# Transformer layer: channel gating, softcapped attention, shared and routed experts

A Trainium2 kernel in raw Bass, and a series of changes to it. Each change is traced through the code, then its result is given.

The kernel runs five hand-written engine streams in one block and orders them with counting semaphores. The first phase loads eight batches into `T`, forms per-channel mean, variance and maximum on Vector, averages means and variances over channel groups with PE, finds a median by counted narrowing and turns it into the coefficients `coefA` and `coefB`. Each batch then passes through layer norm, attention with tanh-capped scores, an output projection and a second norm, with a ring of three PSUM banks carrying projections and transposes. Shared and routed experts follow, with weights and activations split into high and low parts so that three matmuls stand for one product. `dve_step`, counted by the `Steps` object `n`, orders Vector instructions that depend on one another.

## The inputs

The reference program's inputs, by name, type and shape:

~~~text
x: float32 [8, 512, 16, 16]
L0_conv_cfc_w: float32 [512, 3]
L0_conv_bn_w: float32 [512]
L0_conv_bn_b: float32 [512]
L1_attn_w_q: float32 [512, 512]
L1_attn_w_k: float32 [512, 512]
L1_attn_w_v: float32 [512, 512]
L1_attn_w_o: float32 [512, 512]
L1_ffn_gate_w: float32 [8, 512]
L1_ffn_wg: float32 [8, 512, 256]
L1_ffn_wu: float32 [8, 512, 256]
L1_ffn_wd: float32 [8, 256, 512]
L1_ffn_sg: float32 [512, 512]
L1_ffn_su: float32 [512, 512]
L1_ffn_sd: float32 [512, 512]
~~~

## The kernel

This version passes the check below. Parts that the changes do not touch are left out, as marked.

~~~python
from contextlib import ExitStack
import numpy as np
import concourse.bass as bass
from concourse import mybir
B, C, S = 8, 512, 256
NH, D = 16, 32
E, I = 8, 256
IS = 512
P = 128
CB = C // P
TT = S // P
NT = B * TT
GN_CH = C // 32
UK = 3
UP = CB * UK
MED_N = C * UK
CNT = 17
ROUNDS = (7, 9)
RANGE = 128.0
NPAIR = NH // 2
HC = P // D
NTILES = (2 * B * S + E * (P - 1)) // P
TILE_COLS = NTILES + NTILES % 2
PAIRS = 4
BIG = 1e9
SOFTCAP = 30.0
EPS = 1e-5
fp32 = mybir.dt.float32
fp32r = mybir.dt.float32r
fp16 = mybir.dt.float16
i32 = mybir.dt.int32
u32 = mybir.dt.uint32
ALU = mybir.AluOpType
ACT = mybir.ActivationFunctionType
AX = mybir.AxisListType
RING = 3
STEP = ["XN0", "XN1", "X2T0", "X2T1", "GT", "Q0", "K0", "Q1", "K1", "V0", "V1", "YT0", "YT1", "OP0", "OP1"]
GATE_ITEMS = ["X2T0", "X2T1", "GT"]
PARTS = {
# ... lines 40 to 55 left out
class Steps:
    def __init__(self):
        self.n = 0
        self.base = 0
    def up(self):
        self.n += 1
        return self.value()
    def value(self):
        return self.n + self.base
    def enter(self, turn, per):
        self.start, self.per = self.n, per
        self.base = turn * per
    def leave(self, turns):
        assert self.n - self.start == self.per, (self.n - self.start, self.per)
        self.n += (turns - 1) * self.per
        self.base = 0
def layer_kernel(nc, x, params, wqkvo, gate, ws, wgu, wd, out):
    ctx = ExitStack()
    with ctx:
        def sb(name, shape, dt=fp32, scope=ctx):
            return scope.enter_context(nc.sbuf_tensor(name, shape, dt))
        x2_rows = nc.dram_tensor("x2_rows", [B * S, C], fp32, kind="Internal").ap()
        x2_cols = nc.dram_tensor("x2_cols", [B * P, CB * S], fp32, kind="Internal").ap()
# ... lines 79 to 90 left out
        PROBS, SMALL, BATCH = 4 * 2 * 384, 1760, CB * S
        MAIN = PROBS + SMALL
        T_AT = MAIN + 10 * BATCH
        SW_AT = T_AT + B * BATCH
        W_AT = SW_AT + 3 * 2 * CB * C
        def area(name, start):
            scope = ExitStack()
            if start:
                sb(f"below_{name}", [P, start], fp32, scope)
            return scope
        scope = area("T", T_AT)
        T = sb("T", [P, B, BATCH], fp32, scope)
# ... lines 103 to 187 left out
        def xb_part(parity, part):
            return xb[:, 1 - parity, part, :]
# ... lines 190 to 204 left out
        scores = ctx.enter_context(nc.psum_tensor("scores", [P, 4, 512], fp32))
        PS = [scores[:, i, :] for i in range(4)]
        PS += [ctx.enter_context(nc.psum_tensor(f"PS{i}", [P, 512], fp32))[:, :] for i in range(4, 8)]
        score_bank, od_bank, ring_bank = PS[0:4], PS[4], PS[5:8]
        gu_bank, dn_bank = PS[0:2], PS[2:4]
        route_bank, ids_bank = PS[4], PS[5]
        egu_bank, ey_bank, xT_bank, hT_bank = PS[0], PS[2], PS[6], PS[7]
        def sem(name):
            return ctx.enter_context(nc.semaphore(name))
        wait_carrier = sem("wait_carrier")
        x_loaded = [sem(f"x_loaded{b}") for b in range(B)]
        prm_loaded, gate_loaded = sem("prm_loaded"), sem("gate_loaded")
        stage_loaded = [sem(f"stage_loaded{k}") for k in range(3)]
        whi_done, wlo_done = sem("whi_done"), sem("wlo_done")
        fills_done, consts_done = sem("fills_done"), sem("consts_done")
        dve_step, pool_step, act_step = sem("dve_step"), sem("pool_step"), sem("act_step")
        chmean_ready, grpmean_ready, chvar_ready, grpvar_ready = (
            sem("chmean_ready"), sem("grpmean_ready"), sem("chvar_ready"), sem("grpvar_ready"))
        var_ready, root_ready = sem("var_ready"), sem("root_ready")
        u_ready, uT_full = sem("u_ready"), sem("uT_full")
        counts_ready, counts_summed = sem("counts_ready"), sem("counts_summed")
        med_in, med_out = sem("med_in"), sem("med_out")
        z_ready, ez_ready = sem("z_ready"), sem("ez_ready")
        y_ready, t_ready = sem("y_ready"), sem("t_ready")
        var1_ready, rstd1_ready, var2_ready, rstd2_ready = (
            sem("var1_ready"), sem("rstd1_ready"), sem("var2_ready"), sem("rstd2_ready"))
        xn_ready, xt_h_done, x2_ready = sem("xn_ready"), sem("xt_h_done"), sem("x2_ready")
        ring_full = [sem(f"ring_full{k}") for k in range(RING)]
        ring_free = [sem(f"ring_free{k}") for k in range(RING)]
        scores_full, tanh_done, exp_done, mask_done = (
            sem("scores_full"), sem("tanh_done"), sem("exp_done"), sem("mask_done"))
        pv_done, att_ready, att_h_done, att_l_done = (
            sem("pv_done"), sem("att_ready"), sem("att_h_done"), sem("att_l_done"))
        x2_stored, x2T_stored = sem("x2_stored"), sem("x2T_stored")
        attention_over = sem("attention_over")
        wgu_loaded, wd_loaded = [sem(f"wgu_loaded{e}") for e in range(E)], sem("wd_loaded")
        wgu_h_done, wgu_l_pool, wgu_l_dve = sem("wgu_h_done"), sem("wgu_l_pool"), sem("wgu_l_dve")
# ... lines 242 to 255 left out
        residual_stored = [sem(f"residual_stored{b}") for b in range(B)]
        def at(t, b):
            return t[:, bass.ds(b, 1), :].rearrange("p a n -> p (a n)")
        def stand_alone(eng):
            eng.sem_inc(wait_carrier, 1)
        SPLITS = [(e, k) for e in (3, 4, 5, 6, 7, 2, 1, 0) for k in range(2)]
        HALF = CB * I
        DVE_SPLITS = (11, 12, 14, 15)
        def half_of(t, m):
            e, k = SPLITS[m]
            return t[:, e, k * HALF:(k + 1) * HALF]
        def tile_at(b, tt):
            return at(T, b)[:, tt * C:(tt + 1) * C]
        def filled(part, item, s):
            k, used = ring(part, item, s)
            return ring_full[k], used + 1
        def emptied(part, item, s):
            k, used = ring(part, item, s)
            return ring_free[k], used + 1
        NFILLS = 16
        NCONSTS = 8
        NW = 14
        def chunk_of(k, attn, shared):
            t, j = (attn, k) if k < 8 else (shared, k - 8)
            return t[:, j // 2, 1024 * (j % 2):1024 * (j % 2 + 1)]
        block = ctx.enter_context(nc.Block())
        @block.sync
        def _(sp):
            for b in range(B):
                sp.dma_start(at(T, b).rearrange("p (k s) -> p k s", k=CB),
                             x[b].rearrange("(k p) s -> p k s", p=P)).then_inc(x_loaded[b], 16)
            for k in range(NW):
                if k >= 3:
                    sp.wait_ge(wlo_done, k - 2)
                sp.dma_start(stage[:, k % 3, :], chunk_of(k, wqkvo, ws)).then_inc(stage_loaded[k % 3], 16)
            def store_x2(b):
                sp.wait_ge(x2_ready, b + 1)
                sp.dma_start(x2_rows[bass.ds(b * S, S), :].rearrange("(t p) c -> p t c", p=P),
                             x2[:, :].rearrange("p (t c) -> p t c", t=TT)).then_inc(x2_stored, 16)
            def store_x2T(part, b, s):
                sp.wait_ge(*emptied(part, "X2T0", s))
                stand_alone(sp)
                sp.wait_ge(*emptied(part, "X2T1", s))
                sp.dma_start(x2_cols[bass.ds(b * P, P), :], x2T[:, :]).then_inc(x2T_stored, 16)
            store_x2(0)
            with sp.Fori(1, B - 2) as b:
                store_x2T("mid", b - 1, b)
                store_x2(b)
            store_x2T("late", B - 3, B - 2)
            store_x2(B - 2)
            def load_tokens(b):
                if b:
                    sp.wait_ge(xc_loaded, 16 * b)
                    sp.wait_ge(xb_l_done, b)
                sp.wait_ge(x2T_stored, 16 * (b + 1))
                sp.dma_start(xc[:, :], x2_cols[b * P:(b + 1) * P, :]).then_inc(xc_loaded, 16)
            sp.wait_ge(*filled("late", "XN1", B - 2))
            load_tokens(0)
            store_x2T("last", B - 2, B - 1)
            load_tokens(1)
            store_x2(B - 1)
            store_x2T("tail", B - 1, B)
            sp.wait_ge(*filled("last", "OP1", B - 1))
            sp.wait_ge(x2T_stored, 16 * B)
            def load_gate_up(e):
                sp.dma_start(wgu_l[:, e, :].bitcast(fp32), at(wgu, e)).then_inc(wgu_loaded[e], 16)
            load_gate_up(3)
            def store_residual(b):
                sp.wait_ge(dn_free, b + 1)
                sp.dma_start(out[b * S:(b + 1) * S, :].rearrange("(t p) c -> p t c", p=P),
                             at(T, b).rearrange("p (t c) -> p t c", t=TT)).then_inc(residual_stored[b], 16)
            for b in range(1, B):
                if b > 1:
                    load_tokens(b)
                load_gate_up(SPLITS[2 * b][0])
                if b == 3:
                    sp.wait_ge(dn_free, 1)
                    sp.dma_start(out[B * S:B * S + P, :], at(T, 0)[:, 0:C]).then_inc(residual_stored[0], 16)
                if b >= 3:
                    store_residual(b - 3)
            store_residual(B - 3)
            store_residual(B - 2)
            sp.wait_ge(gu_full, CB * B)
            for e in range(E):
                sp.dma_start(at(wd_sb, e), at(wd, e)).then_inc(wd_loaded, 16)
            store_residual(B - 1)
        @block.gpsimd
        def _(pool):
# ... lines 344 to 349 left out
            ):
                pool.affine_select(out=t, in_=t, compare_op=op, fill=fill, base=base, pattern=pattern,
                                   channel_multiplier=mult).then_inc(consts_done, 1)
            pool.wait_ge(consts_done, 4)
            for t, base, pattern in (
                (g_avg[:, :].rearrange("p (a c) -> p a c", c=GN_CH), GN_CH - 1, [[GN_CH, 8], [0, GN_CH]]),
                (g_med[:, :].rearrange("p (a c) -> p a c", c=UP), UP - 1, [[UP, B], [0, UP]]),
            ):
                pool.affine_select(out=t, in_=t, compare_op=ALU.is_ge, fill=0.0, base=base, pattern=pattern,
                                   channel_multiplier=-1).then_inc(consts_done, 1)
            pool.iota(iota_i, pattern=[[1, P]], base=0, channel_multiplier=0).then_inc(consts_done, 1)
            pool.iota(token_i.rearrange("p (a t) -> p a t", a=2), pattern=[[0, 2], [P, NT]], base=0,
                      channel_multiplier=1).then_inc(consts_done, 1)
            for k in range(NW):
                pool.wait_ge(whi_done, k + 1)
                pool.tensor_tensor(chunk_of(k, w_l, sw_l), stage[:, k % 3, :],
                                   chunk_of(k, w_h, sw_h).bitcast(fp32), ALU.subtract).then_inc(wlo_done, 1)
            def rstd_of(var_ready, rstd_ready, b):
                pool.wait_ge(var_ready, b + 1)
                pool.tensor_tensor(rstd[:, :], var_eps[:, :], powers[:, 0:TT], ALU.pow).then_inc(rstd_ready, 1)
# ... lines 370 to 377 left out
            def att_low(b, c):
                pool.wait_ge(att_h_done, 4 * b + c + 1)
                pool.tensor_tensor(att_l[:, c, :], att[:, :], att_h[:, c, :].bitcast(fp32),
                                   ALU.subtract).then_inc(att_l_done, 1)
            def hidden_low(b, j):
                pool.wait_ge(hh_done, CB * b + j + 1)
                pool.tensor_tensor(hl[:, j, :], hf[:, j % 2, :], hh[:, j, :].bitcast(fp32),
                                   ALU.subtract).then_inc(hl_done, 1)
            def step(b, has_next):
                for p in range(5):
# ... lines 388 to 408 left out
            def weight_low(m):
                pool.wait_ge(wgu_h_done, m + 1)
                t = half_of(wgu_l, m)
                pool.tensor_tensor(t, t.bitcast(fp32), half_of(wgu_h, m).bitcast(fp32),
                                   ALU.subtract).then_inc(wgu_l_pool, 1)
            def low_with_weights(b, splits, gathers=()):
                for j in range(CB):
# ... lines 416 to 425 left out
            def gather(t):
                if t >= 3:
                    pool.wait_ge(xT_full, t - 2)
                pool.indirect_dma_start(xg[:, t % 3, :], None, x2_rows[:, :],
                                        bass.IndirectOffsetOnAxis(ids[:, t:t + 1], 0)).then_inc(xg_loaded[t % 3], 16)
            def scatter_add(t):
# ... lines 432 to 437 left out
                pool.indirect_dma_start(out[:, :], bass.IndirectOffsetOnAxis(dest[:, t:t + 1], 0), yo[:, t % 3, :],
                                        None, compute_op=ALU.add).then_inc(y_added, 16)
            low_with_weights(4, (0, 1, 2, 3))
            low_with_weights(5, (4, 5, 6, 7))
            pool.wait_ge(ids_ready, 2)
            low_with_weights(6, (), (0, 1, 2))
            low_with_weights(7, (8, 9, 10))
            weight_low(13)
            for t in range(3, NTILES):
                gather(t)
                if t >= 5:
                    scatter_add(t - 5)
            for t in range(NTILES - 5, NTILES):
                scatter_add(t)
            pool.wait_ge(y_added, 16 * NTILES)
        @block.scalar
        def _(act):
            act.dma_start(prm[:, :], params).then_inc(prm_loaded, 16)
            act.dma_start(gate_sb[:, :, :], gate).then_inc(gate_loaded, 16)
            for k in range(NW):
                act.wait_ge(stage_loaded[k % 3], 16 * (k // 3 + 1))
                act.activation(chunk_of(k, w_h, sw_h), stage[:, k % 3, :], ACT.Copy).then_inc(whi_done, 1)
                if k == 2:
                    act.wait_ge(var_ready, 1)
                    act.activation(root, var2, ACT.Sqrt).then_inc(root_ready, 1)
            act.wait_ge(z_ready, 1)
            act.activation(small[:, 15, :], small[:, 14, :], ACT.Exp, scale=-1.0).then_inc(ez_ready, 1)
            def tokens(part, b, s):
                for tt in range(TT):
                    act.wait_ge(*filled(part, f"YT{tt}", s))
                    k, _ = ring(part, f"YT{tt}", s)
                    act.activation(tile_at(b, tt), ring_bank[k], ACT.Copy).then_inc(ring_free[k], 1)
            def xt_high(part, s):
                for h in range(2):
                    act.wait_ge(*filled(part, f"XN{h}", s))
                    k, _ = ring(part, f"XN{h}", s)
                    act.activation(xt_h[:, 2 * h:2 * h + 2, :].rearrange("p c s -> p (c s)"), ring_bank[k],
                                   ACT.Copy).then_inc(xt_h_done, 1)
            def values(part, s):
                for tt in range(TT):
                    act.wait_ge(*filled(part, f"V{tt}", s))
                    k, _ = ring(part, f"V{tt}", s)
                    act.activation(v[:, tt, :], ring_bank[k], ACT.Copy).then_inc(ring_free[k], 1)
            def soft(b, p, first=False):
                act.wait_ge(scores_full, 8 * b + p + 1)
                if not (first and p < 4):
                    act.wait_ge(pv_done, 4 * b + p // 2 - 1)
                act.activation(probs[:, p % 4, :].rearrange("p (h q) -> p h q", h=2),
                               scores[:, 2 * (p % 2):2 * (p % 2) + 2, 0:384], ACT.Tanh,
                               scale=1.0 / (np.sqrt(D) * SOFTCAP)).then_inc(tanh_done, 1)
                act.wait_ge(tanh_done, 8 * b + p + 1)
                act.activation(probs[:, p % 4, :], probs[:, p % 4, :], ACT.Exp, scale=SOFTCAP).then_inc(exp_done, 1)
            def att_high(b, c):
                act.wait_ge(att_ready, 4 * b + c + 1)
                act.activation(att_h[:, c, :], att[:, :], ACT.Copy).then_inc(att_h_done, 1)
            def x2_transposed(part, s):
                for h in range(2):
                    act.wait_ge(*filled(part, f"X2T{h}", s))
                    k, _ = ring(part, f"X2T{h}", s)
                    act.activation(x2T[:, 512 * h:512 * (h + 1)], ring_bank[k], ACT.Copy).then_inc(ring_free[k], 1)
            def step(part, b, has_front, has_back, has_next):
                first = isinstance(b, int) and b == 0
# ... lines 500 to 523 left out
            def split_high(b, parity):
                act.wait_ge(xc_loaded, 16 * (b + 1))
                act.activation(xb_part(parity, 0), xc[:, :], ACT.Copy).then_inc(xb_h_done, 1)
            tokens("lead", 0, 0)
            xt_high("front", 0)
# ... lines 529 to 536 left out
            def gated_shared(b, j):
                act.wait_ge(gu_full, CB * b + j + 1)
                act.activation(sg[:, j % 2, :], gu_bank[j % 2][:, 0:S], ACT.Silu).then_inc(silu_done, 1)
                act.wait_ge(h_done, CB * b + j + 1)
                act.activation(hh[:, j, :], hf[:, j % 2, :], ACT.Copy).then_inc(hh_done, 1)
            gated_shared(0, 0)
            gated_shared(0, 1)
# ... lines 544 to 547 left out
            def weight_high(m):
                act.wait_ge(wgu_loaded[SPLITS[m][0]], 16)
                act.activation(half_of(wgu_h, m), half_of(wgu_l, m).bitcast(fp32), ACT.Copy).then_inc(wgu_h_done, 1)
            for b in range(1, B):
                for j in range(CB):
# ... lines 553 to 581 left out
            def x_transposed(t):
                act.wait_ge(xT_full, t + 1)
                act.activation(xgT_h[:, :], xT_bank, ACT.Copy).then_inc(xT_h_done, 1)
            def gated(t):
                act.wait_ge(egu_full, t + 1)
                act.activation(es[:, :], egu_bank[:, 0:I], ACT.Silu).then_inc(esilu_done, 1)
# ... lines 588 to 594 left out
        def _(dve):
            n = Steps()
            def fill(t, value):
                dve.memset(t, value).then_inc(fills_done, 1)
            fill(ident[:, :], 0.0)
            fill(before[:, :], 1.0)
            fill(g_avg[:, :], 1.0 / GN_CH)
            fill(g_med[:, :], 1.0)
            fill(ones[:, :], 1.0)
            fill(powers[:, :], -0.5)
            below, lo, lo_part = col[:, 0:1], col[:, 1:2], col[:, 2:3]
            thr, base, width, fourths = col[:, 3:6], col[:, 6:9], col[:, 11:14], col[:, 14:17]
            cnt, flags = col[:, CNT:CNT + 3], col[:, 20:23]
            for j in range(3):
                fill(thr[:, j:j + 1], -RANGE / 2 + (j + 1) * RANGE / 4)
                fill(base[:, j:j + 1], -RANGE / 2 + (j + 1) * RANGE / 16)
                fill(fourths[:, j:j + 1], ((j + 1) / 4 - 1) * RANGE / 4)
            fill(width, RANGE / 4)
            dve.wait_ge(fills_done, NFILLS)
            for b in range(B):
                dve.wait_ge(x_loaded[b], 16)
                xb = at(T, b).rearrange("p (k s) -> p k s", k=CB)
                for k in range(CB):
                    dve.bn_stats(bst[:, CB * b + k, :], xb[:, k, :])
                ins = dve.reduce_max(chmax[:, CB * b:CB * (b + 1)], xb, AX.X)
            ins.then_inc(dve_step, 1)
            dve.wait_ge(dve_step, n.up())
            def step_of(ins):
                ins.then_inc(dve_step, 1)
                return n.up()
            def K(k):
                return small[:, k, :]
            step_of(dve.tensor_tensor(K(0), bst[:, :, 1], bst[:, :, 4], ALU.add))
            step_of(dve.tensor_tensor(K(1), bst[:, :, 1], bst[:, :, 4], ALU.subtract))
            dve.wait_ge(dve_step, step_of(dve.tensor_tensor(K(2), bst[:, :, 2], bst[:, :, 5], ALU.add)))
            dve.tensor_scalar(K(3), K(0), 0.5, None, ALU.mult).then_inc(chmean_ready, 1)
            dve.wait_ge(dve_step, step_of(dve.tensor_tensor(K(4), K(1), K(1), ALU.mult)))
            dve.wait_ge(dve_step, step_of(dve.scalar_tensor_tensor(
                K(5), K(4), S / 4.0, K(2), ALU.mult, ALU.add)))
            dve.wait_ge(grpmean_ready, 1)
            grp_mean = K(6)
            dve.wait_ge(dve_step, step_of(dve.tensor_copy(grp_mean, PS[0][:, 0:n32])))
            dve.wait_ge(dve_step, step_of(dve.tensor_tensor(K(7), K(3), grp_mean, ALU.subtract)))
            dve.wait_ge(dve_step, step_of(dve.tensor_tensor(K(8), K(7), K(7), ALU.mult)))
            dve.scalar_tensor_tensor(K(9), K(5), 1.0 / S, K(8), ALU.mult, ALU.add).then_inc(chvar_ready, 1)
            step_of(dve.tensor_scalar(var2[:, n32:2 * n32], K(5), 1.0 / (S - 1), 1e-30, ALU.mult, ALU.max))
            dve.wait_ge(grpvar_ready, 1)
            dve.tensor_scalar(var2[:, 0:n32], PS[1][:, 0:n32], EPS, None, ALU.add).then_inc(var_ready, 1)
            step_of(dve.tensor_tensor(K(10), chmax, grp_mean, ALU.subtract))
            dve.wait_ge(root_ready, 1)
            dve.wait_ge(dve_step, step_of(dve.reciprocal(inv2, root)))
            dve.wait_ge(dve_step, step_of(dve.tensor_tensor(root2, var2, inv2, ALU.mult)))
            dve.wait_ge(dve_step, step_of(dve.tensor_tensor(root2, root2, root, ALU.add)))
            dve.wait_ge(dve_step, step_of(dve.reciprocal(inv2[:, 0:n32], root2[:, 0:n32])))
            r = inv2[:, n32:2 * n32]
            dve.wait_ge(dve_step, step_of(dve.tensor_scalar(r, inv2[:, 0:n32], 2.0, None, ALU.mult)))
            u3 = u.rearrange("p (n k) -> p n k", k=UK)
            dve.tensor_tensor(u3[:, :, 0], K(7), r, ALU.mult)
            dve.tensor_tensor(u3[:, :, 1], K(10), r, ALU.mult)
            dve.scalar_tensor_tensor(u3[:, :, 2], root2[:, n32:2 * n32], 0.5, r, ALU.mult, ALU.mult).then_inc(u_ready, 1)
            dve.wait_ge(uT_full, 1)
            dve.wait_ge(dve_step, step_of(dve.tensor_copy(uT, PS[2][0:B * UP, 0:P])))
# ... lines 657 to 663 left out
            def new_thresholds(i):
                dve.wait_ge(counts_summed, i + 1)
                dve.wait_ge(dve_step, step_of(dve.tensor_scalar(
                    flags, PS[3][0:B * UP, 0:3], MED_N / 2 - 0.5, 0.0, ALU.is_lt, ALU.add, accum_out=below)))
                dve.wait_ge(dve_step, step_of(dve.scalar_tensor_tensor(
                    thr, width, below, base, ALU.mult, ALU.add)))
            def new_base():
                dve.wait_ge(dve_step, step_of(dve.tensor_scalar(col[:, 11:17], col[:, 11:17], 0.25, None, ALU.mult)))
                dve.wait_ge(dve_step, step_of(dve.tensor_scalar(base, fourths, thr[:, 0:1], None, ALU.add)))
            def narrow(i):
                new_thresholds(i)
                counts()
                new_base()
            def find_lo(dst):
                dve.wait_ge(dve_step, step_of(dve.tensor_tensor(dst, thr[:, 0:1], width[:, 0:1], ALU.subtract)))
            counts()
            first_rounds, rounds = ROUNDS[0], ROUNDS[0] + ROUNDS[1]
# ... lines 681 to 688 left out
            step_of(dve.tensor_scalar(uT, uT, lo_part, None, ALU.subtract))
            dve.wait_ge(dve_step, step_of(dve.tensor_scalar(col[:, 3:9], col[:, 3:9], lo_part, None, ALU.subtract)))
            counts()
            with dve.Fori(0, (rounds - 1 - first_rounds) // 4) as i:
# ... lines 693 to 699 left out
            def least(dst, bound):
                dve.wait_ge(dve_step, step_of(dve.tensor_scalar(junk[:, 0, :], uT, bound, BIG, ALU.is_le, ALU.mult)))
                dve.wait_ge(dve_step, step_of(dve.tensor_tensor(junk[:, 1, :], junk[:, 0, :], uT, ALU.add)))
                return dve.tensor_reduce(dst, junk[:, 1, :], AX.X, ALU.min)
            def of_batch(k):
                return row[0:1, k, :].rearrange("p (b n) -> p b n", b=B)
# ... lines 706 to 712 left out
            dve.tensor_scalar(junk[:, 2, :], uT, thr[:, 0:1], 0.0, ALU.is_le, ALU.add,
                              accum_out=cnt[:, 1:2]).then_inc(med_in, 1)
            least(cnt[:, 2:3], thr[:, 0:1]).then_inc(med_in, 1)
            dve.wait_ge(med_out, 3)
# ... lines 717 to 740 left out
                uw[:, 0, :].rearrange(by_b, b=B), uw[:, 2, :].rearrange(by_b, b=B),
                prm[:, 0:UP].unsqueeze(1).to_broadcast([P, B, UP]), ALU.mult)))
            dve.wait_ge(dve_step, step_of(dve.tensor_reduce(
                K(11), uw[:, 0, :].rearrange("p (n k) -> p n k", k=UK), AX.X, ALU.add)))
            bn_scale = float(1.0 / np.sqrt(np.float32(1.0) + np.float32(EPS)))
            dve.wait_ge(dve_step, step_of(dve.scalar_tensor_tensor(
                K(12).rearrange(by_b, b=B), K(11).rearrange(by_b, b=B), bn_scale,
                prm[:, UP:UP + CB].unsqueeze(1).to_broadcast([P, B, CB]), ALU.mult, ALU.mult)))
            dve.tensor_tensor(K(14).rearrange(by_b, b=B), K(12).rearrange(by_b, b=B),
                              prm[:, UP + CB:UP + 2 * CB].unsqueeze(1).to_broadcast([P, B, CB]),
                              ALU.add).then_inc(z_ready, 1)
            dve.wait_ge(ez_ready, 1)
            dve.wait_ge(dve_step, step_of(dve.tensor_scalar(K(0), K(15), 1.0, None, ALU.add)))
            dve.wait_ge(dve_step, step_of(dve.reciprocal(K(1), K(0))))
            dve.wait_ge(dve_step, step_of(dve.tensor_tensor(K(2), K(1), r, ALU.mult)))
            step_of(dve.tensor_scalar(coefA[:, :], K(2), 1.0, None, ALU.add))
            dve.wait_ge(dve_step, step_of(dve.scalar_tensor_tensor(
                coefB[:, :], grp_mean, -1.0, K(2), ALU.mult, ALU.mult)))
            dve.wait_ge(consts_done, NCONSTS)
            step_of(dve.tensor_copy(iota_f[:, :], iota_i))
            dve.wait_ge(dve_step, step_of(dve.tensor_copy(token_f[:, :], token_i)))
            def affine(b):
                xb = at(T, b).rearrange("p (k s) -> p k s", k=CB)
                ab, bb = coefA[:, bass.ds(b * CB, CB)], coefB[:, bass.ds(b * CB, CB)]
                for k in range(CB):
                    ins = dve.tensor_scalar(front[:, k * S:(k + 1) * S], xb[:, k, :], ab[:, k:k + 1], bb[:, k:k + 1],
                                            ALU.mult, ALU.add)
                ins.then_inc(y_ready, 1)
            def layernorm(dst, b, var_ready, rstd_ready):
                stand_alone(dve)
                for tt in range(TT):
                    step_of(dve.bn_stats(bn6[:, tt, :], tile_at(b, tt)))
                dve.wait_ge(dve_step, n.value())
                stand_alone(dve)
                for tt in range(TT):
                    step_of(dve.bn_aggr(mean_var[:, tt, :], bn6[:, tt, :]))
                dve.wait_ge(dve_step, n.value())
                dve.tensor_scalar(var_eps[:, :], mean_var[:, :, 1], EPS, None, ALU.add).then_inc(var_ready, 1)
                dve.wait_ge(rstd_ready, b + 1)
                for tt in range(TT):
# ... lines 781 to 783 left out
            def first_norm(part, b, s):
                for tt in range(TT):
                    dve.wait_ge(*emptied(part, f"YT{tt}", s))
                layernorm(front, b, var1_ready, rstd1_ready).then_inc(xn_ready, 1)
            def xt_low(part, b, s):
                for h in range(2):
                    dve.wait_ge(xt_h_done, 2 * b + h + 1)
                    k, _ = ring(part, f"XN{h}", s)
                    dve.tensor_tensor(xt_l[:, 2 * h:2 * h + 2, :].rearrange("p c s -> p (c s)"), ring_bank[k],
                                      xt_h[:, 2 * h:2 * h + 2, :].rearrange("p c s -> p (c s)").bitcast(fp32),
                                      ALU.subtract).then_inc(ring_free[k], 1)
            def project_out(part, item, s):
                dve.wait_ge(*filled(part, item, s))
                k, _ = ring(part, item, s)
                h = int(item[1])
                dst = (qT if item[0] == "Q" else kT)[:, 2 * h:2 * h + 2, :].rearrange("p c s -> p (c s)")
                dve.tensor_copy(dst, ring_bank[k]).then_inc(ring_free[k], 1)
            def normalise(b, c, first=False):
                dve.wait_ge(pv_done, 4 * b + c + 1)
                dve.wait_ge(dve_step, step_of(dve.reciprocal(rden[:, :], od_bank[:, S:2 * S])))
                if not first:
                    dve.wait_ge(att_l_done, 4 * b + c)
                dve.tensor_tensor(att[:, :], od_bank[:, 0:S], rden[:, :], ALU.mult).then_inc(att_ready, 1)
            def gate_top(part, b, s):
# ... lines 808 to 812 left out
                for tt in range(TT):
                    step_of(dve.max(top8[:, tt, :], lg[:, tt * E:(tt + 1) * E]))
                dve.wait_ge(dve_step, n.value())
                stand_alone(dve)
                for tt in range(TT):
                    step_of(dve.max_index(idx8[:, tt, :], top8[:, tt, :], lg[:, tt * E:(tt + 1) * E]))
                dve.wait_ge(dve_step, n.value())
                step_of(dve.tensor_copy(maxes[:, bass.ds(b * TT, TT), :], top8[:, :, :]))
                dve.wait_ge(dve_step, step_of(dve.tensor_copy(topi[:, bass.ds(b * TT, TT), :], idx8[:, :, :])))
            def second(part, b, s, first=False):
# ... lines 823 to 829 left out
                if not first:
                    dve.wait_ge(x2_stored, 16 * b)
                layernorm(x2, b, var2_ready, rstd2_ready).then_inc(x2_ready, 1)
            def hidden_shared(b, j, first=False):
                dve.wait_ge(silu_done, CB * b + j + 1)
                if not (first and j < 2):
                    dve.wait_ge(hl_done, CB * b + j - 1)
                dve.tensor_tensor(hf[:, j % 2, :], gu_bank[j % 2][:, S:2 * S], sg[:, j % 2, :],
                                  ALU.mult).then_inc(h_done, 1)
            def split_low(b, parity):
                dve.wait_ge(xb_h_done, b + 1)
                dve.tensor_tensor(xb_part(parity, 1), xc[:, :], xb_part(parity, 0).bitcast(fp32),
                                  ALU.subtract).then_inc(xb_l_done, 1)
            def step(part, b, has_front, has_back, has_next):
                first = isinstance(b, int) and b == 0
# ... lines 845 to 884 left out
            def add_shared(b):
                dve.wait_ge(dn_full, b + 1)
                for tt in range(TT):
                    ins = dve.tensor_tensor(tile_at(b, tt), dn_bank[tt], tile_at(b, tt), ALU.add)
                ins.then_inc(dn_free, 1)
# ... lines 890 to 903 left out
            R = [r4[:, k, :, :] for k in range(4)]
# ... lines 905 to 951 left out
            def tile_experts():
                dve.wait_ge(dve_step, step_of(dve.tensor_tensor(
                    te[:, :, :], iota_f[0:1, 0:NTILES].unsqueeze(2).to_broadcast([1, NTILES, E]),
                    s8[0:1, 2, :].unsqueeze(1).to_broadcast([1, NTILES, E]), ALU.is_ge)))
                dve.wait_ge(dve_step, step_of(dve.tensor_reduce(te_f[:, :], te[:, :, :], AX.X, ALU.add)))
                dve.tensor_scalar(tile_expert[:, :], te_f[:, :], -1.0, None, ALU.add).then_inc(experts_ready, 1)
# ... lines 958 to 1014 left out
            def weight_low(m):
                dve.wait_ge(wgu_h_done, m + 1)
                t = half_of(wgu_l, m)
                dve.tensor_tensor(t, t.bitcast(fp32), half_of(wgu_h, m).bitcast(fp32),
                                  ALU.subtract).then_inc(wgu_l_dve, 1)
            for b in range(4, B):
                shared(b, b % 2, b + 1 < B)
            for m in DVE_SPLITS[2:]:
                weight_low(m)
            def hidden(t):
                dve.wait_ge(esilu_done, t + 1)
                dve.tensor_tensor(eh[:, :], egu_bank[:, I:2 * I], es[:, :], ALU.mult).then_inc(eh_ready, 1)
            def hidden_T(t):
                dve.wait_ge(hT_full, t + 1)
                dve.tensor_copy(ehT[:, :], hT_bank[:, 0:I]).then_inc(hT_ready, 1)
            def x_low(t):
                dve.wait_ge(xT_h_done, t + 1)
                dve.tensor_tensor(xgT_l[:, :], xT_bank, xgT_h[:, :].bitcast(fp32), ALU.subtract).then_inc(xT_ready, 1)
            def expert_out(t, k, uses):
                dve.wait_ge(ey_full, t + 1)
                if not (isinstance(uses, int) and uses == 0):
                    dve.wait_ge(y_added, 16 * (t - 2))
                dve.tensor_scalar(yo[:, k, :], ey_bank, slot_w[:, bass.ds(t, 1)], None, ALU.mult).then_inc(yo_ready, 1)
            def three_tiles(i, start=False, end=False):
                for k in range(3):
# ... lines 1040 to 1056 left out
        def _(pe):
            def triple(out, parts, lhs, rhs):
                products = [(k, a, b) for k in parts for a, b in ((0, 0), (0, 1), (1, 0))]
                for m, (k, a, b) in enumerate(products):
                    ins = pe.matmul(out, lhs(k, a), rhs(k, b), start=m == 0, stop=m == len(products) - 1)
                return ins
            pe.wait_ge(chmean_ready, 1)
            pe.wait_ge(consts_done, NCONSTS)
            pe.matmul(PS[0][:, 0:n32], g_avg[:, :], small[:, 3, :], start=True, stop=True).then_inc(grpmean_ready, 1)
            pe.wait_ge(chvar_ready, 1)
            pe.matmul(PS[1][:, 0:n32], g_avg[:, :], small[:, 9, :], start=True, stop=True).then_inc(grpvar_ready, 1)
            pe.wait_ge(u_ready, 1)
            pe.transpose(PS[2][0:B * UP, 0:P], u, ident[:, :]).then_inc(uT_full, 1)
            UPS = B * UP
# ... lines 1071 to 1083 left out
            def begin(part, item, s):
                k, used = ring(part, item, s)
                if not (isinstance(used, int) and used == 0):
                    pe.wait_ge(ring_free[k], used)
                return ring_bank[k], ring_full[k]
# ... lines 1089 to 1105 left out
            def wslice(t, j, k, lo_, hi_):
                return t[:, j, k * C + lo_:k * C + hi_]
            def heads_projection(part, item, s):
                j = "QK".index(item[0])
                bank, full = begin(part, item, s)
                for m in range(2):
                    lo_ = (2 * int(item[1]) + m) * P
                    ins = triple(bank[:, m * S:(m + 1) * S], range(CB),
                                 lambda k, a: wslice((w_h, w_l)[a], j, k, lo_, lo_ + P),
                                 lambda k, a: (xt_h, xt_l)[a][:, k, :])
                ins.then_inc(full, 1)
            def values_projection(part, s, tt):
                bank, full = begin(part, f"V{tt}", s)
                triple(bank, range(CB), lambda k, a: (xt_h, xt_l)[a][:, k, tt * P:(tt + 1) * P],
                       lambda k, a: wslice((w_h, w_l)[a], 2, k, 0, C)).then_inc(full, 1)
            def head_scores(b, p, first):
                if not (first and p < 2):
                    pe.wait_ge(tanh_done, 8 * b + p - 1)
                for h in (2 * p, 2 * p + 1):
                    bank, c, r = score_bank[2 * (p % 2) + h % 2], h // HC, D * (h % HC)
                    pe.matmul(bank[:, 0:S], kT[r:r + D, c, 0:P], qT[r:r + D, c, :], start=True, stop=True)
                    ins = pe.matmul(bank[:, S:S + P], kT[r:r + D, c, P:S], qT[r:r + D, c, P:S], start=True, stop=True)
                ins.then_inc(scores_full, 1)
            def head_values(b, c, first):
                pe.wait_ge(mask_done, 8 * b + 2 * c + 2)
                if not (first and c == 0):
                    pe.wait_ge(att_ready, 4 * b + c)
                for off, lhs in ((0, lambda h, tt: v[:, tt, h * D:(h + 1) * D]), (S, lambda h, tt: ones[:, 0:D])):
                    for tt in range(TT):
                        for j in range(HC):
                            h = HC * c + j
                            pr = probs[:, (h // 2) % 4, 384 * (h % 2):384 * (h % 2 + 1)]
                            ins = pe.matmul(od_bank[j * D:(j + 1) * D, off + tt * P:off + S], lhs(h, tt),
                                            pr[:, 0:S] if tt == 0 else pr[:, S:S + P], start=tt == 0, stop=tt == TT - 1,
                                            skip_group_check=True)
                ins.then_inc(pv_done, 1)
            def out_projection(part, b):
                pe.wait_ge(att_l_done, 4 * b + 4)
                for tt in range(TT):
                    bank, full = begin(part, f"OP{tt}", b)
                    triple(bank, range(CB), lambda k, a: (att_h, att_l)[a][:, k, tt * P:(tt + 1) * P],
                           lambda k, a: wslice((w_h, w_l)[a], 3, k, 0, C)).then_inc(full, 1)
            def gate_transposes(part, b, s):
                pe.wait_ge(x2_ready, b + 1)
                transposes(part, "X2T", x2, s)
# ... lines 1151 to 1161 left out
            def front_transposes(part, b, s):
                pe.wait_ge(xn_ready, b + 1)
                transposes(part, "XN", front, s)
            def front_split(part, s):
                pe.wait_ge(*emptied(part, "XN0", s))
                pe.wait_ge(*emptied(part, "XN1", s))
# ... lines 1168 to 1176 left out
            def step(part, b, has_front, has_back, has_next):
# ... lines 1178 to 1184 left out
                if first:
                    pe.wait_ge(*emptied("front", "V0", 0))
                    pe.wait_ge(*emptied("front", "V1", 0))
                head_values(b, 0, first)
                if has_back:
# ... lines 1190 to 1230 left out
            for item in ("Q0", "K0", "Q1", "K1"):
                pe.wait_ge(*emptied("front", item, 0))
            pe.wait_ge(gate_loaded, 16)
            step("first", 0, True, False, True)
# ... lines 1235 to 1262 left out
            def gather_T(t, k, turn):
                pe.wait_ge(xg_loaded[k], 16 * (turn + 1))
                for c in range(CB):
                    ins = pe.transpose(xT_bank[:, c * P:(c + 1) * P], xg[:, k, c * P:(c + 1) * P], ident[:, :])
                ins.then_inc(xT_full, 1)
# ... lines 1268 to 1297 left out
            def expert_hidden(t, e):
                pe.wait_ge(xT_ready, t + 1)
                w = at(wgu_h, e), at(wgu_l, e)
                triple(egu_bank, range(CB), lambda k, a: (xgT_h, xgT_l)[a][:, k * P:(k + 1) * P],
                       lambda k, a: w[a][:, k * 2 * I:(k + 1) * 2 * I]).then_inc(egu_full, 1)
            def hidden_T(t):
                pe.wait_ge(eh_ready, t + 1)
                for c in range(I // P):
                    ins = pe.transpose(hT_bank[:, c * P:(c + 1) * P], eh[:, c * P:(c + 1) * P], ident[:, :])
                ins.then_inc(hT_full, 1)
# ... lines 1308 to 1317 left out
            def load_expert(t, k):
                pe.reg_load(expert_reg[k], tile_expert[0:1, bass.ds(t, 1)])
            def expert_in(k):
                return pe.snap(expert_reg[k], min_val=0, max_val=E - 1)
# ... lines 1322 to 1343 left out
def kernel(**inputs):
# ... lines 1345 to 1347 left out
    def by_rows(w):
        return w.reshape(-1, P, w.shape[-1]).transpose(1, 0, 2).reshape(P, -1)
    def channels(w):
        return w.reshape(CB, P, -1).transpose(1, 0, 2).reshape(P, -1)
# ... lines 1352 to 1365 left out
    for name, array in arrays.items():
        array = np.ascontiguousarray(array)
        ins[f"in_{name}"] = array
        args.append(nc.dram_tensor(f"in_{name}", array.shape, mybir.dt.from_np(array.dtype), kind="ExternalInput").ap())
    args.append(nc.dram_tensor("out_tokens", (B * S + P, C), fp32, kind="ExternalOutput").ap())
# ... lines 1371 to 1375 left out
~~~

## The check

Each version is built for the chip and then run in the instruction-level simulator with its race detector on. The run must end, and the outputs must be finite and agree with the reference within bounds. A version can fail by a data race (a PSUM bank conflict among them), a semaphore race, a deadlock, NaN or inf, wrong values, a read of memory that it has not written, or a refusal by the build. The simulator fills memory that was never written with NaN and refuses most reads of bytes that still belong to an earlier tile.

## Change 1, to the kernel above

~~~diff
--- before.py
+++ after.py
@@ -1121,10 +1121,11 @@
             def head_scores(b, p, first):
                 if not (first and p < 2):
                     pe.wait_ge(tanh_done, 8 * b + p - 1)
-                for h in (2 * p, 2 * p + 1):
-                    bank, c, r = score_bank[2 * (p % 2) + h % 2], h // HC, D * (h % HC)
-                    pe.matmul(bank[:, 0:S], kT[r:r + D, c, 0:P], qT[r:r + D, c, :], start=True, stop=True)
-                    ins = pe.matmul(bank[:, S:S + P], kT[r:r + D, c, P:S], qT[r:r + D, c, P:S], start=True, stop=True)
+                for tt in range(TT):
+                    for h in (2 * p, 2 * p + 1):
+                        bank, c, r = score_bank[2 * (p % 2) + h % 2], h // HC, D * (h % HC)
+                        ins = pe.matmul(bank[:, tt * S:S + tt * P], kT[r:r + D, c, tt * P:(tt + 1) * P],
+                                        qT[r:r + D, c, tt * P:S], start=True, stop=True)
                 ins.then_inc(scores_full, 1)
             def head_values(b, c, first):
                 pe.wait_ge(mask_done, 8 * b + 2 * c + 2)
~~~

The change reorders the matmuls in `head_scores` so that both heads' first key blocks are issued before both heads' second key blocks, with slices computed from `tt`. Two things are to be checked: whether the `tt` slices of `bank`, `kT` and `qT` name the same regions as before and keep earlier results in each bank intact, and whether the single `scores_full` increment covers all four matmuls.

With `S` = 256, `P` = 128 and `TT` = 2, `tt` = 0 gives `bank[:, 0:256]`, keys 0:128 and queries 0:256; `tt` = 1 gives `bank[:, 256:384]`, keys 128:256 and queries 128:256. The removed lines named the same regions. Head `2 * p` uses bank `2 * (p % 2)` and head `2 * p + 1` the next one, so each bank still receives its wide block and then its narrow one. Every matmul has `start=True, stop=True` and its own columns. The Trainium skill's page "PSUM — Partial Sum Buffer" says that such a start clears status bits over the bank and leaves data alone, so columns 0:256 survive, and nothing accumulates onto them.

`ins` leaves the loops as the fourth matmul issued. The same page has matmuls complete in program order, so its increment follows all four. `scores_full` rises once per call, matching `8 * b + p + 1` in `soft`, which reads columns 0:384 of both banks. The wait for `tanh_done` at `8 * b + p - 1` still precedes the first matmul, so pair `p - 2` has been read out.

Verdict: it passes the check.

Result: the version passed the check.

## Change 2, to the kernel above

~~~diff
--- before.py
+++ after.py
@@ -12,6 +12,7 @@
 NT = B * TT
 GN_CH = C // 32
 UK = 3
+ACT_STATS = 3
 UP = CB * UK
 MED_N = C * UK
 CNT = 17
@@ -611,6 +612,10 @@
                 fill(fourths[:, j:j + 1], ((j + 1) / 4 - 1) * RANGE / 4)
             fill(width, RANGE / 4)
             dve.wait_ge(fills_done, NFILLS)
+            dve.wait_ge(consts_done, NCONSTS)
+            dve.tensor_copy(iota_f[:, :], iota_i).then_inc(dve_step, 1)
+            dve.tensor_copy(token_f[:, :], token_i).then_inc(dve_step, 1)
+            n.n = 2
             for b in range(B):
                 dve.wait_ge(x_loaded[b], 16)
                 xb = at(T, b).rearrange("p (k s) -> p k s", k=CB)
@@ -756,9 +761,7 @@
             step_of(dve.tensor_scalar(coefA[:, :], K(2), 1.0, None, ALU.add))
             dve.wait_ge(dve_step, step_of(dve.scalar_tensor_tensor(
                 coefB[:, :], grp_mean, -1.0, K(2), ALU.mult, ALU.mult)))
-            dve.wait_ge(consts_done, NCONSTS)
-            step_of(dve.tensor_copy(iota_f[:, :], iota_i))
-            dve.wait_ge(dve_step, step_of(dve.tensor_copy(token_f[:, :], token_i)))
+            dve.wait_ge(dve_step, n.value())
             def affine(b):
                 xb = at(T, b).rearrange("p (k s) -> p k s", k=CB)
                 ab, bb = coefA[:, bass.ds(b * CB, CB)], coefB[:, bass.ds(b * CB, CB)]
~~~

The change adds an `ACT_STATS` constant and moves the copies into `iota_f` and `token_f` from after `coefB` to before the batch statistics, setting `n.n = 2`. Two things are to be checked: whether every later `dve_step` wait counts the two early increments exactly, and whether `consts_done` can reach `NCONSTS` while the Vector stream waits there, before any statistics are computed.

Before the moved copies, the Vector stream increments only `fills_done`, so `dve_step` and `n.n` are both 0. The copies add 1 each and `n.n = 2` records them. The last `reduce_max` adds a third and `n.up()` returns 3, so that wait passes only when both copies and the statistics have finished. Later printed waits take their values from `n`, and `step_of` pairs one increment with one `up()`. The new wait on `n.value()` after `coefB` asks for increments already issued and adds none. The count is exact, and `tile_experts`, which reads `iota_f`, stands behind it. `ACT_STATS` is read nowhere.

On Pool, `pool.wait_ge(consts_done, 4)` is followed by two `affine_select` and two `iota` instructions with one increment each, which makes 8 = `NCONSTS`. They work in place on filled tensors or generate indices; none takes a statistic, and Pool's wait on `whi_done` comes after them. Vector has issued and awaited its 16 fills (six, nine in the loop, and `width`) before it stops here. In the printed lines Pool therefore needs nothing more from Vector, and the wait ends.

Verdict: it passes the check.

Result: the version passed the check.

## Change 3, on top of change 1

~~~diff
--- before.py
+++ after.py
@@ -12,6 +12,7 @@
 NT = B * TT
 GN_CH = C // 32
 UK = 3
+ACT_STATS = 2
 UP = CB * UK
 MED_N = C * UK
 CNT = 17
@@ -220,6 +221,7 @@
         dve_step, pool_step, act_step = sem("dve_step"), sem("pool_step"), sem("act_step")
         chmean_ready, grpmean_ready, chvar_ready, grpvar_ready = (
             sem("chmean_ready"), sem("grpmean_ready"), sem("chvar_ready"), sem("grpvar_ready"))
+        act_sums = sem("act_sums")
         var_ready, root_ready = sem("var_ready"), sem("root_ready")
         u_ready, uT_full = sem("u_ready"), sem("uT_full")
         counts_ready, counts_summed = sem("counts_ready"), sem("counts_summed")
@@ -454,6 +456,21 @@
         def _(act):
             act.dma_start(prm[:, :], params).then_inc(prm_loaded, 16)
             act.dma_start(gate_sb[:, :, :], gate).then_inc(gate_loaded, 16)
+            cols = [(b, k, CB * b + k) for b in range(B - ACT_STATS, B) for k in range(CB)]
+            nb = n32 - CB * ACT_STATS
+            unread = [t[:, S * k:S * (k + 1)] for t in (x2T, x2) for k in range(CB)]
+            for b, k, c in cols:
+                act.wait_ge(x_loaded[b], 16)
+                ins = act.activation(unread[c - nb], at(T, b)[:, k * S:(k + 1) * S], ACT.Copy,
+                                     accum_out=small[:, 12, c:c + 1])
+            ins.then_inc(act_sums, 1)
+            act.wait_ge(act_sums, 1)
+            act.activation(small[:, 13, nb:n32], small[:, 12, nb:n32], ACT.Copy, scale=-1.0 / S).then_inc(act_sums, 1)
+            act.wait_ge(act_sums, 2)
+            for b, k, c in cols:
+                ins = act.activation(unread[c - nb], at(T, b)[:, k * S:(k + 1) * S], ACT.Square,
+                                     bias=small[:, 13, c:c + 1], accum_out=small[:, 5, c:c + 1])
+            ins.then_inc(act_sums, 1)
             for k in range(NW):
                 act.wait_ge(stage_loaded[k % 3], 16 * (k // 3 + 1))
                 act.activation(chunk_of(k, w_h, sw_h), stage[:, k % 3, :], ACT.Copy).then_inc(whi_done, 1)
@@ -611,11 +628,16 @@
                 fill(fourths[:, j:j + 1], ((j + 1) / 4 - 1) * RANGE / 4)
             fill(width, RANGE / 4)
             dve.wait_ge(fills_done, NFILLS)
+            dve.wait_ge(consts_done, NCONSTS)
+            dve.tensor_copy(iota_f[:, :], iota_i).then_inc(dve_step, 1)
+            dve.tensor_copy(token_f[:, :], token_i).then_inc(dve_step, 1)
+            n.n = 2
             for b in range(B):
                 dve.wait_ge(x_loaded[b], 16)
                 xb = at(T, b).rearrange("p (k s) -> p k s", k=CB)
-                for k in range(CB):
-                    dve.bn_stats(bst[:, CB * b + k, :], xb[:, k, :])
+                if b < B - ACT_STATS:
+                    for k in range(CB):
+                        dve.bn_stats(bst[:, CB * b + k, :], xb[:, k, :])
                 ins = dve.reduce_max(chmax[:, CB * b:CB * (b + 1)], xb, AX.X)
             ins.then_inc(dve_step, 1)
             dve.wait_ge(dve_step, n.up())
@@ -624,13 +646,19 @@
                 return n.up()
             def K(k):
                 return small[:, k, :]
-            step_of(dve.tensor_tensor(K(0), bst[:, :, 1], bst[:, :, 4], ALU.add))
-            step_of(dve.tensor_tensor(K(1), bst[:, :, 1], bst[:, :, 4], ALU.subtract))
-            dve.wait_ge(dve_step, step_of(dve.tensor_tensor(K(2), bst[:, :, 2], bst[:, :, 5], ALU.add)))
-            dve.tensor_scalar(K(3), K(0), 0.5, None, ALU.mult).then_inc(chmean_ready, 1)
-            dve.wait_ge(dve_step, step_of(dve.tensor_tensor(K(4), K(1), K(1), ALU.mult)))
+            nb = n32 - CB * ACT_STATS
+            kb = [small[:, k, 0:nb] for k in range(6)]
+            mean_of, m2_of = bst[:, 0:nb, 1:5:3], bst[:, 0:nb, 2:6:3]
+            step_of(dve.tensor_tensor(kb[0], mean_of[:, :, 0], mean_of[:, :, 1], ALU.add))
+            step_of(dve.tensor_tensor(kb[1], mean_of[:, :, 0], mean_of[:, :, 1], ALU.subtract))
+            dve.wait_ge(dve_step, step_of(dve.tensor_tensor(kb[2], m2_of[:, :, 0], m2_of[:, :, 1], ALU.add)))
+            dve.wait_ge(act_sums, 2)
+            step_of(dve.tensor_scalar(small[:, 3, nb:n32], small[:, 13, nb:n32], -1.0, None, ALU.mult))
+            dve.tensor_scalar(kb[3], kb[0], 0.5, None, ALU.mult).then_inc(chmean_ready, 1)
+            dve.wait_ge(dve_step, step_of(dve.tensor_tensor(kb[4], kb[1], kb[1], ALU.mult)))
             dve.wait_ge(dve_step, step_of(dve.scalar_tensor_tensor(
-                K(5), K(4), S / 4.0, K(2), ALU.mult, ALU.add)))
+                kb[5], kb[4], S / 4.0, kb[2], ALU.mult, ALU.add)))
+            dve.wait_ge(act_sums, 3)
             dve.wait_ge(grpmean_ready, 1)
             grp_mean = K(6)
             dve.wait_ge(dve_step, step_of(dve.tensor_copy(grp_mean, PS[0][:, 0:n32])))
@@ -756,9 +784,7 @@
             step_of(dve.tensor_scalar(coefA[:, :], K(2), 1.0, None, ALU.add))
             dve.wait_ge(dve_step, step_of(dve.scalar_tensor_tensor(
                 coefB[:, :], grp_mean, -1.0, K(2), ALU.mult, ALU.mult)))
-            dve.wait_ge(consts_done, NCONSTS)
-            step_of(dve.tensor_copy(iota_f[:, :], iota_i))
-            dve.wait_ge(dve_step, step_of(dve.tensor_copy(token_f[:, :], token_i)))
+            dve.wait_ge(dve_step, n.value())
             def affine(b):
                 xb = at(T, b).rearrange("p (k s) -> p k s", k=CB)
                 ab, bb = coefA[:, bass.ds(b * CB, CB)], coefB[:, bass.ds(b * CB, CB)]
~~~

The change gives the last two batches' channel sums and squares to `act.activation`, with outputs in slices of `x2T` and `x2`, and moves the `iota_f` and `token_f` copies to the start. Two things are to be checked: whether every write to an `unread` slice is ordered against all other accesses of those bytes, and whether `act_sums` and `chmean_ready` cover all columns of `small` before their readers.

`unread` holds eight 256-column slices, four of `x2T` and four of `x2`, and `c - nb` runs from 0 to 7, so within a pass each activation has its own destination. The Copy and Square of one column share a slice, and the waits for `act_sums` 1 and 2 stand between them. The Trainium skill's page "PSUM — Partial Sum Buffer" calls the Scalar and Vector queues strict FIFO, so the increment on the last activation stands for those before it. Vector waits for `act_sums` 3 before `K(7)`; `layernorm(x2, ...)` and the fill in `x2_transposed` come behind that.

With `nb` = 24, Vector writes row 3 in columns 24 to 31 after `act_sums` 2, then columns 0 to 23 in the instruction that raises `chmean_ready` for PE. Row 5 takes columns 0 to 23 from Vector under a `dve_step` wait and 24 to 31 from the Squares, behind `act_sums` 3. `bst` is read only in 0 to 23, the columns `bn_stats` fills. ACT needs only loads for its three increments, so no circle forms.

Verdict: it passes the check.

Result: the version passed the check.

## Change 4, on top of change 3

~~~diff
--- before.py
+++ after.py
@@ -468,7 +468,7 @@
             act.activation(small[:, 13, nb:n32], small[:, 12, nb:n32], ACT.Copy, scale=-1.0 / S).then_inc(act_sums, 1)
             act.wait_ge(act_sums, 2)
             for b, k, c in cols:
-                ins = act.activation(unread[c - nb], at(T, b)[:, k * S:(k + 1) * S], ACT.Square,
+                ins = act.activation(x2T[:, 0:S], at(T, b)[:, k * S:(k + 1) * S], ACT.Square,
                                      bias=small[:, 13, c:c + 1], accum_out=small[:, 5, c:c + 1])
             ins.then_inc(act_sums, 1)
             for k in range(NW):
~~~

The change makes every `ACT.Square` activation of the statistics pass write its elementwise output to `x2T[:, 0:S]` instead of its own `unread` slice. Two things are to be checked: whether consecutive Square writes to `x2T[:, 0:S]` are ordered with respect to one another, and whether the wait on `act_sums` orders them after the Copy pass that wrote the same bytes.

The Square loop has no wait in its body; the one wait is `act.wait_ge(act_sums, 2)` ahead of it. Its eight activations, for `b` = 6, 7 and `k` = 0 to 3, now all write `x2T[:, 0:S]`, and the only increment, `ins.then_inc(act_sums, 1)`, is attached to the eighth. For `b` = 6, the Square of `k` = 0 starts behind the wait, and the Square of `k` = 1 writes the same 256 columns without any semaphore that reports the first one finished. Queue order gives the order of issue, not a completed write. The accumulator outputs lie in separate columns of row 5, so the clash is on `x2T` alone.

Against the Copy pass, `x2T[:, 0:S]` was written by the Copy with `c - nb` = 0. The eighth Copy raises `act_sums` to 1, the row 13 activation waits for that and raises it to 2, and the Squares wait for 2. That order holds.

The loop therefore breaks at its second Square, a write-write race. No printed line reads these outputs before `x2_transposed` replaces them.

Verdict: it fails with a data race.

Result: the version failed with a data race.

~~~text
RaceCondition: Single-core race (core 0)
WRITE(x2T) without proper synchronization with prior op WRITE(x2T) which is Activation instruction #12, but this WRITE is only synchronized with Activation instructions through #11.
Prior Instruction I-932 : ACT Activation wait:S[act_sums]>=2 out=[dt.float32@x2T_set:[[1024, 128], [1, 256]], dt.float32@kT_set+184:[[1024, 128], [1, 1]]] in=[dt.float32@T_set+6144:[[8192, 128], [1, 256]], dt.float32@kT_set+440:[[1024, 128], [1, 1]], 1, 0] func=ActivationFunctionType.Square 
Current Instruction I-933 : ACT Activation out=[dt.float32@x2T_set:[[1024, 128], [1, 256]], dt.float32@kT_set+185:[[1024, 128], [1, 1]]] in=[dt.float32@T_set+6400:[[8192, 128], [1, 256]], dt.float32@kT_set+441:[[1024, 128], [1, 1]], 1, 0] func=ActivationFunctionType.Square 
~~~
